# A change to a kernel

A Trainium2 kernel in raw Bass. Each change is traced through the code before it is run; then its result is given, and at the end why.

## The inputs

The reference program's inputs, by name, type and shape:

~~~text
x: float32 [100000, 64]
src: int32 [25000]
dst: int32 [25000]
edge_attr_32: float32 [25000, 32]
L0_gnn_W1: float32 [64, 128]
L0_gnn_b1: float32 [128]
L0_gnn_W2: float32 [128, 64]
L0_gnn_b2: float32 [64]
L1_gnn_W1: float32 [5, 64, 128]
L1_gnn_b1: float32 [5, 128]
L1_gnn_W2: float32 [5, 128, 64]
L1_gnn_b2: float32 [5, 64]
L1_gnn_We1: float32 [5, 32, 64]
L1_gnn_be1: float32 [5, 64]
L1_gnn_We2: float32 [5, 64, 64]
L1_gnn_be2: float32 [5, 64]
L1_gnn_res_w: float32 [5]
L1_gnn_dot_scale: float32 [5]
L1_gnn_ln_g: float32 [5, 64]
L1_gnn_ln_b: float32 [5, 64]
~~~

## The kernel

This version passes the check below. Parts that the changes do not touch are left out, as marked.

~~~python
import concourse.bass as bass
from concourse import mybir
from contextlib import ExitStack, contextmanager
fp32 = mybir.dt.float32
i32 = mybir.dt.int32
ALU = mybir.AluOpType
ACT = mybir.ActivationFunctionType
AX = mybir.AxisListType
N = 100000
E = 25000
F = 64
HID = 128
EF = 32
L = 5
# ... lines 15 to 17 left out
P = 128
ET = 8
BE = ET * P
BODIES = -(-E // BE)
EP = BODIES * BE
# ... lines 23 to 30 left out
FULL = N // (P * NB)
# ... lines 32 to 35 left out
W1_C, W2_C, E1_C, E2_C, G_C, B_C, BIAS_C = 0, 128, 192, 320, 448, 512, 576
WC = BIAS_C + 4
CREDIT = 4
class Body:
# ... lines 40 to 46 left out
    def at(self, back, skip=0):
# ... lines 48 to 52 left out
    def of(self, d):
# ... lines 54 to 62 left out
def staged(eng, count, *stages, layer=0):
    top = max(ahead for ahead, _ in stages)
    def beside(c, j, lo, hi):
        bodies = {}
        for ahead, step in stages:
            if lo <= c + ahead < hi:
                if ahead not in bodies:
                    bodies[ahead] = Body(eng, c + ahead, j, count, layer)
                step(bodies[ahead])
    turns = (count - top) // 4
    for c in range(-top, 0):
        beside(c, 0, 0, count)
    with eng.Fori(0, turns) as j:
        for c in range(4):
            beside(c, j, 0, count)
    for c in range(count - 4 * turns):
        beside(c, turns, 0, count - 4 * turns)
# ... lines 80 to 86 left out
def norm_stats(nc, dve, t, s, b, of, g0, g1, np_=P):
    for g in range(g0, g1):
        last = nc.vector.bn_stats(t["st"][0:np_, g, :], of[0:np_, g, :])
    return last
def norm_moments(nc, dve, t, s, b, G, np_=P):
# ... lines 92 to 97 left out
    nc.vector.scalar_tensor_tensor(t["d2"][0:np_, 0:G], t["df"][0:np_, 0:G], 0.25, t["df"][0:np_, 0:G], ALU.mult, ALU.mult).then_inc(s["dsq"], 1)
    dve.wait_ge(s["dsq"], b.now)
    nc.vector.scalar_tensor_tensor(t["var"][0:np_, 0:G], t["m2"][0:np_, 0:G], 1.0 / F, t["d2"][0:np_, 0:G], ALU.mult, ALU.add).then_inc(s["var"], 1)
def norm_rstd(nc, act, t, s, b, G, epsc, np_=P):
# ... lines 102 to 104 left out
    nc.scalar.activation(t["rs"][0:np_, 0:G], t["ln"][0:np_, 0:G], ACT.Exp, scale=-0.5).then_inc(s["rstd"], 1)
# ... lines 106 to 111 left out
def gnn_kernel(nc, x, src, dst, ea, l0w1, l0b1, l0w2, l0b2, w1, b1, w2, b2, we1, be1, we2, be2,
               res_w, dot_scale, ln_g, ln_b, out):
    def dram(name, shape, dt):
        return nc.dram_tensor(name, shape, dt, kind="Internal").ap()
    agg_d = dram("agg_d", (N + P, F), fp32)
    x1_d = dram("x1_d", (N, F), fp32)
    map_d = dram("map_d", (N, 1), i32)
    src_d = dram("src_d", (EP + 2,), i32)
    dst_d = dram("dst_d", (EP + 2,), i32)
    ea_d = dram("ea_d", (EP, EF), fp32)
# ... lines 122 to 127 left out
    with ctx:
        def sb(name, shape, dt=fp32):
            return ctx.enter_context(nc.sbuf_tensor(name, shape, dt))
        def pool_sem(name):
            return ctx.enter_context(nc.semaphore(name))
        ident = sb("ident", [P, P])
        cen = sb("cen", [P, P])
        avg = sb("avg", [P, P])
        ceng = sb("ceng", [P, L, P])
        cenb = sb("cenb", [P, L])
        gcol = sb("gcol", [P, L])
        bcol = sb("bcol", [P, L])
        b20 = sb("b20", [P, 1])
# ... lines 141 to 144 left out
        w10 = sb("w10", [P, HID])
        w20 = sb("w20", [P, F])
        b10 = sb("b10", [P, 1])
        wall = sb("wall", [P, L, WC])
        wcur = sb("wcur", [P, WC])
        rd = sb("rd", [P, 2, L])
        rds = sb("rds", [P, L])
# ... lines 152 to 154 left out
        srcf = sb("srcf", [P, TILES])
        rowi = sb("rowi", [P, TILES], i32)
        pidx = sb("pidx", [P, 2, TILES], i32)
# ... lines 158 to 163 stand in the diff
        layers(nc, locals())
@contextmanager
def semaphores(nc, prefix, clear=True):
    mine = []
    with ExitStack() as held:
        def sem(name):
            mine.append(held.enter_context(nc.semaphore(prefix + name)))
            return mine[-1]
        yield sem
        if clear:
            with nc.Block() as block:
                @block.sync
                def _(sp):
                    for k in mine:
# ... lines 178 to 184 stand in the diff
    CH = 1280
    with semaphores(nc, "") as sem, ExitStack() as ctx:
        def sb(name, shape, dt=fp32):
            return ctx.enter_context(nc.sbuf_tensor(name, shape, dt))
        mapfill = sb("mapfill", [CP, N // CP], i32)
# ... lines 190 to 205 left out
        s_ranki = sb("s_ranki", [P, 1], i32)
        s_listi = sb("s_listi", [P, 1], i32)
        s_srci = sb("s_srci", [P, 1], i32)
# ... lines 209 to 228 stand in the diff
        keys_in, tile_in, moved = (v["pool_sem"](k) for k in ("keys_in", "tile_in", "moved"))
        block = ctx.enter_context(nc.Block())
        @block.sync
        def _(sp):
            sp.dma_start(dst_d[1:E + 1].rearrange("(a b) -> a b", a=8), dst.rearrange("(a b) -> a b", a=8)).then_inc(copied, 16)
            sp.dma_start(src_d[1:E + 1].rearrange("(a b) -> a b", a=8), src.rearrange("(a b) -> a b", a=8)).then_inc(copied, 16)
            sp.dma_start(ea_d[0:E, :].rearrange("(a b) f -> a (b f)", a=100), ea.rearrange("(a b) f -> a (b f)", a=100)).then_inc(copied, 16)
            sp.wait_ge(filled, 1)
            sp.dma_start(dst_d[E + 1:EP + 2].rearrange("(a b) -> a b", a=1), v_pad := padi[0:1, :]).then_inc(padded, 16)
            sp.dma_start(src_d[E + 1:EP + 2].rearrange("(a b) -> a b", a=1), v_pad).then_inc(padded, 16)
            sp.dma_start(dst_d[0:1].rearrange("(a b) -> a b", a=1), prec[:]).then_inc(padded, 16)
            sp.dma_start(src_d[0:1].rearrange("(a b) -> a b", a=1), prec[:]).then_inc(padded, 16)
            sp.wait_ge(filled, 2)
# ... lines 242 to 280 stand in the diff
            nc.gpsimd.memset(v["tril"][:], 1.0).then_inc(base_made, 1)
            pool.wait_ge(base_made, 1)
            nc.gpsimd.affine_select(out=ident[:], in_=ident[:], compare_op=ALU.not_equal, fill=1.0, base=0,
# ... lines 284 to 286 left out
            nc.gpsimd.iota(v["spare"][:], pattern=[[1, 1]], base=N, channel_multiplier=1, allow_small_or_imprecise_dtypes=True)
# ... lines 288 to 290 left out
            nc.gpsimd.memset(v["onesc"][:], 1.0).then_inc(base_made, 1)
            pool.wait_ge(flag_set, 1)
            unsorted = pool.value_load(unsorted_i[0:1, 0:1], min_val=0, max_val=P)
            with pool.If(unsorted > 0):
                pool.dma_start(allkeys[:], dst_d[1:EP + 1].rearrange("(o e) -> o e", o=1).to_broadcast([P, EP])).then_inc(keys_in, 16)
# ... lines 296 to 299 left out
                def move(lo, n, np_):
# ... lines 301 to 306 left out
                    for to, at, of in ((dst_d.rearrange("(e o) -> e o", o=1), s_listi, s_dsti),
                                       (src_d.rearrange("(e o) -> e o", o=1), s_listi, s_srci), (ea_d, s_ranki, s_ea)):
                        pool.indirect_dma_start(out=to, out_offset=bass.IndirectOffsetOnAxis(ap=at[0:np_, 0:1], axis=0),
                                                in_=of[0:np_, :], in_offset=None).then_inc(moved, 16)
# ... lines 311 to 315 left out
        @block.vector
        def _(dve):
            chain = [0]
            def link(ins):
                chain[0] += 1
                ins.then_inc(dchain, 1)
                dve.wait_ge(dchain, chain[0])
            link(nc.vector.memset(avg[:], 0.0))
            nc.vector.memset(avg[0:F, 0:F], 1.0 / F)
            nc.vector.memset(avg[F:P, F:P], 1.0 / F)
            nc.vector.memset(padi[:], PADV)
# ... lines 327 to 352 stand in the diff
                dve.wait_ge(keys_in, 16)
                dve.wait_ge(iotas, 1)
                def rank(t, n, np_):
# ... lines 356 to 359 left out
                    dve.drain()
                    with dve.Fori(0, EP // CH) as c:
# ... lines 362 to 364 left out
                        dve.drain()
                        nc.vector.scalar_tensor_tensor(s_eq[0:np_, :], iotaf[0:np_, :], s_edge[0:np_, 0:1], s_eq[0:np_, :],
                                                       ALU.is_lt, ALU.mult)
                        dve.drain()
                        nc.vector.tensor_tensor(s_lt[0:np_, :], s_lt[0:np_, :], s_eq[0:np_, :], ALU.add)
                        nc.vector.tensor_scalar(s_edge[:], s_edge[:], float(CH), None, ALU.subtract)
                        dve.drain()
                        nc.vector.tensor_reduce(s_sum[0:np_, :], s_lt[0:np_, :], AX.X, ALU.add)
                        dve.drain()
                        nc.vector.tensor_tensor(s_rank[0:np_, :], s_rank[0:np_, :], s_sum[0:np_, :], ALU.add)
                        dve.drain()
# ... lines 376 to 381 left out
        @block.tensor
        def _(pe):
# ... lines 384 to 399 stand in the diff
        raw = {k: sb(f"raw_{k}", [HT, 2, P], i32) for k in ("src", "cur", "prv", "nxt")}
        rowf = {k: sb(f"rowf_{k}", [HT, 2, P]) for k in ("src", "dst", "last", "eq", "flag")}
        srcbc = sb("srcbc", [P, 2, BE], i32)
        ean = sb("ean", [P, 2, ET, EF])
        eat = sb("eat", [2 * EF, 2, GRP])
        G = sb("fs_G", [P, 2, ET, F])
        H = sb("fs_H", [P, ET, F])
        eq = sb("fs_eq", [P, ET, P])
        junk = sb("fs_junk", [P, ET, P])
        sums = sb("fs_sums", [P, 2, ET, F])
        sc = sb("fs_sc", [P, ET])
        cnt = sb("fs_cnt", [P, ET])
        okm = sb("fs_okm", [P, ET])
        first = sb("fs_first", [P, ET])
# ... lines 414 to 428 stand in the diff
        src_in = [sem("src_in0"), sem("src_in1")]
        ea_in = [sem("ea_in0"), sem("ea_in1")]
        eat_out = [sem("eat_out0"), sem("eat_out1")]
        gathered = [v["pool_sem"](f"gathered{u}") for u in (0, 1)]
        one_added = [v["pool_sem"](f"one_added{k}") for k in range(ET)]
# ... lines 434 to 438 left out
        block = ctx.enter_context(nc.Block())
        ea_v = ea_d.rearrange("(b a k p) f -> b a k p f", a=2, k=ET // 2, p=P)
        @block.sync
        def _(sp):
            for k in body_sems:
                sp.sem_inc(s[k], CREDIT)
            for h in (0, 1):
                lo, hi = h * EP // 2, (h + 1) * EP // 2
                for k, of, o in (("src", src_d, 1), ("cur", dst_d, 1), ("prv", dst_d, 0), ("nxt", dst_d, 2)):
                    sp.dma_start(raw[k][:, h, :], of[lo + o:hi + o].rearrange("(q j) -> q j", j=P)).then_inc(raw_in, 16)
            sp.dma_start(eat_d[0], flags[0:2 * EF, 0:GRP]).then_inc(eat_out[0], 16)
# ... lines 450 to 462 stand in the diff
                             fv[:, a, :, :].to_broadcast([F, BODIES, GRP])).then_inc(flags_in, 16)
            def load(b):
                sp.wait_ge(s["eqs"], b.older)
                sp.dma_start(srcbc[:, b.u, :], src_d[bass.ds(b.i * BE + 1, BE)].rearrange("(o e) -> o e", o=1).to_broadcast([P, BE])).then_inc(src_in[b.u], 16)
                sp.wait_ge(s["ea_turned"], b.older)
                for a in (0, 1):
                    sp.dma_start(ean[:, b.u].rearrange("p (k a) f -> p a k f", a=2)[:, a],
                                 ea_d[bass.ds(b.i * BE + a * GRP, GRP), :].rearrange("(k p) f -> p k f", p=P)).then_inc(ea_in[b.u], 16)
# ... lines 471 to 477 stand in the diff
        def _(pool):
            pool.wait_ge(lists, 1)
            pool.wait_ge(g_clear, 1)
            def ready(b):
                pool.wait_ge(s["act_in"], b.older)
                nc.gpsimd.tensor_copy(gi[:, b.u, :], dsti[:, bass.ds(b.i * ET, ET)]).then_inc(s["copied"], 1)
                wait_apart(pool, passed, (s["copied"], b.now))
            def ready_to_add(b):
                pool.wait_ge(agg_zeroed, 16 * CLEARS)
                wait_apart(pool, passed, (s["addrs"], b.now), (s["summed"], b.now))
            def add_one(k):
                def step(b):
                    pool.indirect_dma_start(out=agg_d, out_offset=bass.IndirectOffsetOnAxis(ap=addi[:, b.u, k:k + 1], axis=0),
                                            in_=sums[:, b.u, k, :], in_offset=None, compute_op=ALU.add).then_inc(one_added[k], 16)
                return step
            def gather_one(k):
                def step(b):
                    pool.indirect_dma_start(out=G[:, b.u, k, :], out_offset=None, in_=x,
                                            in_offset=bass.IndirectOffsetOnAxis(ap=gi[:, b.u, k:k + 1], axis=0),
                                            bounds_check=N - 1, oob_is_err=False).then_inc(gathered[b.u], 16)
                return step
            def landed(k):
                def step(b):
                    wait_apart(pool, passed, (one_added[k], b.value("adds", (b.i + 1) * 16)))
                return step
            def all_added(b):
                pool.sem_inc(s["added"], 1)
            steps = [(2, ready), (0, ready_to_add)]
            for k in range(ET):
                steps += [(0, add_one(k)), (2, gather_one(k)), (0, landed(k))]
# ... lines 508 to 513 stand in the diff
                act.wait_ge(eat_out[b.u], b.in2())
                nc.scalar.copy(eat[:, b.u, :], PS[3][0:2 * EF, 0:GRP]).then_inc(s["eat_set"], 1)
                norm_rstd(nc, act, t, s, b, ET, epsc)
                act.wait_ge(s["eat_set"], b.now)
                act.dma_start(eat_d[bass.ds(b.i, 1)].rearrange("o f c -> (o f) c"), eat[:, b.u, :]).then_inc(eat_out[b.u], 16)
            def back(b):
                act.wait_ge(s["selected"], b.now)
                act.wait_ge(s["added"], b.older)
                nc.scalar.copy(sums[:, b.u].rearrange("p k f -> p (k f)"), PS[4][:]).then_inc(s["summed"], 1)
            staged(act, BODIES, (0, back), (1, front))
            act.wait_ge(eat_out[0], 16 * ((BODIES + 1) // 2 + 1))
            act.wait_ge(eat_out[1], 16 * (BODIES // 2 + 1))
        @block.vector
        def _(dve):
            chain = [0]
            def link(ins):
# ... lines 530 to 536 stand in the diff
            nc.vector.tensor_copy(rowf["dst"][:], raw["cur"][:])
            nc.vector.tensor_tensor(rowf["flag"][:], raw["cur"][:], raw["prv"][:], ALU.is_equal)
            link(nc.vector.tensor_tensor(rowf["eq"][:], raw["cur"][:], raw["nxt"][:], ALU.is_equal))
            link(nc.vector.scalar_tensor_tensor(rowf["last"][:], rowf["eq"][:], float(FAR), rowf["dst"][:], ALU.mult, ALU.add))
            nc.vector.memset(junk[:], 0.0).then_inc(dchain, 1)
            chain[0] += 1
            dve.wait_ge(turned, 1)
            for to, n in ((srci, 0), (srcf, 0), (dsti, 1), (lasti, 2)):
                nb = BODIES
                last = nc.vector.tensor_copy(to[:].rearrange("p (b k a) -> p b a k", b=nb, a=2),
                                             PS[n][:, 0:TILES].rearrange("p (b a k) -> p b a k", b=nb, a=2))
            last.then_inc(lists, 1)
            dve.wait_ge(lists, 1)
            def front(b):
# ... lines 551 to 559 left out
                for k in range(ET):
                    last = nc.vector.tensor_tensor_reduce(out=junk[:, k, :], in0=eq[:, k, :], in1=tril[:], scale=1.0, scalar=0.0,
                                                          op0=ALU.mult, op1=ALU.add, accum_out=cnt[:, k:k + 1])
                last.then_inc(s["cnts"], 1)
                nc.vector.tensor_scalar(okm[:], sc[:], float(N), None, ALU.is_lt).then_inc(s["oks"], 1)
                dve.wait_ge(s["cnts"], b.now)
                dve.wait_ge(s["oks"], b.now)
                nc.vector.scalar_tensor_tensor(first[:], cnt[:], 0.5, okm[:], ALU.is_lt, ALU.mult).then_inc(s["firsts"], 1)
                dve.wait_ge(s["firsts"], b.now)
                nc.vector.scalar_tensor_tensor(rel[:], sc[:], spare[:, 0:1], first[:], ALU.subtract, ALU.mult).then_inc(s["rels"], 1)
# ... lines 570 to 574 left out
                norm_moments(nc, dve, t, s, b, ET)
                nc.vector.scalar_tensor_tensor(t["ctr"][:], over(t["tw"][:], F), -0.5, G[:, b.u], ALU.mult, ALU.add).then_inc(s["centred"], 1)
                dve.wait_ge(s["centred"], b.now)
# ... lines 578 to 583 stand in the diff
            for n, k in enumerate(("src", "dst", "last")):
                for h in (0, 1):
                    last = nc.tensor.transpose(PS[n][:, h * HT:(h + 1) * HT], rowf[k][:, h, :], ident[0:HT, 0:HT])
            last.then_inc(turned, 1)
            def front(b):
                wait_apart(pe, pe_passed, (ea_in[b.u], b.in2(2)), (s["eat_set"], b.prev))
                for k in range(ET // 2):
                    last = nc.tensor.transpose(PS[3][0:2 * EF, k * P:(k + 1) * P],
                                               ean[:, b.u, 2 * k:2 * k + 2, :].rearrange("p a f -> p (a f)"), ident[:])
                last.then_inc(s["ea_turned"], 1)
            def back(b):
                pe.wait_ge(s["act_in"], b.now)
                pe.wait_ge(s["summed"], b.prev)
                for k in range(ET):
# ... lines 598 to 603 stand in the diff
    srci, lasti, rowi, pidx, PS, PS2 = (v[k] for k in ("srci", "lasti", "rowi", "pidx", "PS", "PS2"))
    BN = P * NB
    BLK = FULL + 1
    with semaphores(nc, "fm_") as sem, ExitStack() as ctx:
        def sb(name, shape, dt=fp32):
            return ctx.enter_context(nc.sbuf_tensor(name, shape, dt))
# ... lines 610 to 615 left out
        R = sb("fm_R", [P, 2, 512])
# ... lines 617 to 622 left out
        mapped = [v["pool_sem"](f"mapped{u}") for u in (0, 1)]
        looked = [v["pool_sem"](f"fm_looked{u}") for u in (0, 1)]
        body_sems = NORM_SEMS + ("act_in", "with_sums", "turned", "turned_set", "hidden", "hidden_set", "mlp", "out_set", "natural", "sum_set")
# ... lines 626 to 630 left out
        block = ctx.enter_context(nc.Block())
        def rows(b):
            if isinstance(b.i, int) and b.i == FULL:
                return slice(FULL * BN, N), TAIL
            return bass.ds(b.i * BN, BN), P
        def nparts(b):
            return TAIL if isinstance(b.i, int) and b.i == FULL else P
        @block.sync
        def _(sp):
            for k in s.values():
                sp.sem_inc(k, CREDIT)
            def load(b):
                r, n = rows(b)
                sp.wait_ge(s["sum_set"], b.oldest)
                sp.dma_start(X[0:n, b.w], x[r, :].rearrange("(p g) f -> p g f", g=NB)).then_inc(x_in[b.w], 16)
                sp.dma_start(A[0:n, b.w], agg_d[r, :].rearrange("(p g) f -> p g f", g=NB)).then_inc(x_in[b.w], 16)
            def store(b):
                r, n = rows(b)
                sp.wait_ge(s["sum_set"], b.now)
                sp.dma_start(x1_d[r, :].rearrange("(p g) f -> p g f", g=NB), Y[0:n, b.u]).then_inc(y_out[b.u], 16)
            sp.wait_ge(yclear, 1)
# ... lines 652 to 658 stand in the diff
        def _(dve):
            nc.vector.memset(Y[:], 0.0).then_inc(yclear, 1)
            def front(b):
                n = nparts(b)
                dve.wait_ge(x_in[b.w], b.in4(2))
# ... lines 664 to 669 stand in the diff
            def add_sums(b):
                n = nparts(b)
                dve.wait_ge(s["act_in"], b.now)
                dve.wait_ge(s["turned"], b.prev)
                nc.vector.tensor_tensor(HA[0:n], H[0:n], A[0:n, b.w], ALU.add).then_inc(s["with_sums"], 1)
            def back(b):
                n = nparts(b)
                dve.wait_ge(s["natural"], b.now)
# ... lines 678 to 684 stand in the diff
                pool.wait_ge(s["map_sent"], b.older)
                nc.gpsimd.tensor_copy(pi[:, b.u, :], lasti[:, bass.ds(b.i * ET, ET)])
                nc.gpsimd.tensor_copy(pv[:, b.u, :], rowi[:, bass.ds(b.i * ET, ET)]).then_inc(s["map_idx"], 1)
                wait_apart(pool, passed, (s["map_idx"], b.now))
                for k in range(ET):
                    pool.indirect_dma_start(out=map_d, out_offset=bass.IndirectOffsetOnAxis(ap=pi[:, b.u, k:k + 1], axis=0),
                                            in_=pv[:, b.u, k:k + 1], in_offset=None,
                                            bounds_check=N - 1, oob_is_err=False).then_inc(mapped[b.u], 16)
            def filled(b):
                pool.wait_ge(mapped[b.u], b.in2(ET))
                pool.sem_inc(s["map_sent"], 1)
            def look(b):
                pool.wait_ge(s["looked_set"], b.older)
                nc.gpsimd.tensor_copy(pi[:, b.u, :], srci[:, bass.ds(b.i * ET, ET)])
                nc.gpsimd.memset(pv[:, b.u, :], FAR).then_inc(s["look_idx"], 1)
                wait_apart(pool, passed, (s["look_idx"], b.now))
                for k in range(ET):
                    pool.indirect_dma_start(out=pv[:, b.u, k:k + 1], out_offset=None, in_=map_d,
                                            in_offset=bass.IndirectOffsetOnAxis(ap=pi[:, b.u, k:k + 1], axis=0),
                                            bounds_check=N - 1, oob_is_err=False).then_inc(looked[b.u], 16)
            def found(b):
                pool.wait_ge(looked[b.u], b.in2(ET))
                nc.gpsimd.tensor_copy(pidx[:, 0, bass.ds(b.i * ET, ET)], pv[:, b.u, :]).then_inc(s["looked_set"], 1)
            staged(pool, BODIES, (1, fill_map), (0, filled))
            staged(pool, BODIES, (1, look), (0, found))
        @block.scalar
        def _(act):
            nc.scalar.preload_act_table_set(ACT_SET)
            def rstd(b):
                norm_rstd(nc, act, t, s, b, NB, epsc, nparts(b))
            def turned(b):
                n = nparts(b)
                act.wait_ge(s["turned"], b.now)
                act.wait_ge(s["hidden"], b.prev)
                nc.scalar.copy(HT_[:, 0:4 * n], PS[0][:, 0:4 * n]).then_inc(s["turned_set"], 1)
            def back(b):
                n = nparts(b)
                act.wait_ge(s["hidden"], b.now)
                act.wait_ge(s["mlp"], b.prev)
                nc.scalar.activation(R[:, :, 0:4 * n], PS2[:].rearrange("p (a c) -> p a c", a=2)[:, :, 0:4 * n], ACT.Relu,
                                     bias=b10[:, 0:1]).then_inc(s["hidden_set"], 1)
            def out_turned(b):
                n = nparts(b)
# ... lines 728 to 734 stand in the diff
                n = nparts(b)
                pe.wait_ge(s["with_sums"], b.now)
                pe.wait_ge(s["turned_set"], b.prev)
                for k in range(NB // 2):
                    last = nc.tensor.transpose(PS[0][:, k * n:(k + 1) * n],
                                               HA[0:n, 2 * k:2 * k + 2, :].rearrange("p a f -> p (a f)"), ident[0:n, 0:n])
                last.then_inc(s["turned"], 1)
            def up(b):
                n = nparts(b)
                pe.wait_ge(s["turned_set"], b.now)
                pe.wait_ge(s["hidden_set"], b.prev)
                for a in (0, 1):
                    last = nc.tensor.matmul(PS2[:, a * 512:a * 512 + 4 * n], w10[a * F:(a + 1) * F, :],
                                            HT_[a * F:(a + 1) * F, 0:4 * n], start=True, stop=True)
                last.then_inc(s["hidden"], 1)
            def back(b):
                n = nparts(b)
# ... lines 752 to 764 left out
def layers(nc, v):
    x1_d, map_d, st_d, st_rows, xd_d, eat_d, out = (v[k] for k in ("x1_d", "map_d", "st_d", "st_rows", "xd_d", "eat_d", "out"))
    ident, cen, avg, ceng, cenb, epsc, gcol, bcol = (v[k] for k in ("ident", "cen", "avg", "ceng", "cenb", "epsc", "gcol", "bcol"))
    wall, wcur, flags, srci, dsti, lasti, pidx = (v[k] for k in ("wall", "wcur", "flags", "srci", "dsti", "lasti", "pidx"))
    PS, PS2 = v["PS"], v["PS2"]
    NORMS = L + 1
    S2 = 2 * ET
    with semaphores(nc, "ly_", clear=False) as sem, ExitStack() as ctx:
        def sb(name, shape, dt=fp32):
            return ctx.enter_context(nc.sbuf_tensor("ly_" + name, shape, dt))
# ... lines 775 to 799 left out
        x1_in = [v["pool_sem"](f"x1_in{w}") for w in range(4)]
        xd_out = [sem(f"xd_out{w}") for w in range(4)]
        st_in = [sem(f"st_in{w}") for w in range(4)]
        looked = [v["pool_sem"](f"looked{w}") for w in range(4)]
# ... lines 804 to 806 left out
        scattered = [v["pool_sem"](f"scattered{u}") for u in (0, 1)]
        xn_in = [sem(f"xn_in{w}") for w in range(4)]
        on_out = [sem("on_out0"), sem("on_out1")]
        edge_sems = ("idx", "turned", "xt", "e_up", "e1", "e1_leaky", "hidden", "hb", "hb_leaky", "e_down", "e2", "mlp", "msg", "scan_a",
# ... lines 811 to 815 left out
        norm_sems = tuple((k, q) for q in range(NORMS) for k in ("centred", "squared", "var", "log", "rstd", "normed"))
# ... lines 817 to 829 left out
        block = ctx.enter_context(nc.Block())
# ... lines 831 to 844 left out
        def _(sp):
# ... lines 846 to 867 left out
            def load_targets(b):
                sp.wait_ge(sl["gone"], b.at(2, L - 1))
# ... lines 870 to 890 left out
        def _(pool):
# ... lines 892 to 896 left out
            def gather_x1(b):
                wait_apart(pool, passed, (s["idx"], b.now), (xd_out[b.w], b.in4()))
                for k in range(S2):
                    pool.indirect_dma_start(out=X1[:, b.w, k, :], out_offset=None, in_=x1_d,
                                            in_offset=bass.IndirectOffsetOnAxis(ap=gi[:, b.w, k:k + 1], axis=0),
                                            bounds_check=N - 1, oob_is_err=False).then_inc(x1_in[b.w], 16)
            def idx(b):
                pool.wait_ge(s["turned"], b.oldest)
# ... lines 905 to 913 left out
            def scatter(b):
                wait_apart(pool, passed, (sl["idx"], b.at(0, L - 1)), (sl["final"], b.at(0, L - 1)))
                for k in range(ET):
                    pool.indirect_dma_start(out=out, out_offset=bass.IndirectOffsetOnAxis(ap=li[:, b.u, k:k + 1], axis=0),
                                            in_=XD[:, b.u, k, :], in_offset=None,
                                            bounds_check=N - 1, oob_is_err=False).then_inc(scattered[b.u], 16)
            def scattered_all(b):
                pool.wait_ge(scattered[b.u], b.in2(ET, skip=L - 1))
                pool.sem_inc(sl["gone"], 1)
            def begin(l):
                pool.wait_ge(weights, l + 1)
                if isinstance(l, int):
                    for u in (0, 1):
                        pool.wait_ge(on_out[u], 16 * (L - 1) * ((BODIES + 1 - u) // 2) + 16)
# ... lines 928 to 930 left out
        def _(pe):
            def turn(ready):
                def step(b):
# ... lines 934 to 938 left out
                    last.then_inc(s["turned"], 1)
# ... lines 940 to 942 left out
            def e_up(b):
                pe.wait_ge(ea_in[b.w], b.in4())
                pe.wait_ge(s["xt"], b.prev)
                nc.tensor.matmul(EDGE_IN[:], wcur[0:2 * EF, E1_C:E1_C + HID], EAT[:, b.w, :], start=True, stop=True).then_inc(s["e_up"], 1)
# ... lines 947 to 953 left out
            def e_down(b):
                pe.wait_ge(s["e1_leaky"], b.now)
                nc.tensor.matmul(EDGE_IN[:], wcur[:, E2_C:E2_C + HID], E1[:], start=True, stop=True).then_inc(s["e_down"], 1)
# ... lines 957 to 962 left out
            def shift_a(b):
                wait_apart(pe, pe_passed, (s["scan_a"], b.now))
                nc.tensor.matmul(EDGE_OUT[F:P, 0:1], ident[0:F, 0:F], AG[0:F, GRP - 1:GRP], start=True, stop=True).then_inc(s["shift_a"], 1)
            def shift_b(b):
                wait_apart(pe, pe_passed, (s["scan_b"], b.now))
                nc.tensor.matmul(EDGE_OUT[0:F, 0:1], ident[F:P, F:P], AG[F:P, GRP - 1:GRP], start=True, stop=True).then_inc(s["shift_b"], 1)
            def turn_back(b):
# ... lines 970 to 972 left out
                last.then_inc(s["back"], 1)
            def n_in(b):
                pe.wait_ge(xn_in[b.w], b.in4())
                pe.wait_ge(sn[("normed", 4)], b.of(AHEAD[4] - AHEAD[0] - 1))
# ... lines 977 to 990 left out
            def n_v(q):
                def step(b):
                    pe.wait_ge(sn[("squared", q)], b.now)
                    pe.wait_ge(*bank_free(q, b, "log"))
                    if q == CHAIN_STEPS[0][0]:
                        pe.wait_ge(sn["sum"], b.of(AHEAD[NORMS - 1] - AHEAD[q] - 1))
# ... lines 997 to 1014 left out
        def _(act):
# ... lines 1016 to 1036 left out
            def rstd(G):
# ... lines 1038 to 1068 left out
        def _(dve):
# ... lines 1070 to 1115 left out
            def add_sums(b):
# ... lines 1117 to 1187 left out
def kernel(**inputs):
# ... lines 1189 to 1194 left out
    for name in _INS:
        a = _np.ascontiguousarray(inputs[name])
        arrays[f"in_{name}_dram"] = a
        args.append(nc.dram_tensor(f"in_{name}_dram", a.shape, _mybir.dt.from_np(a.dtype), kind="ExternalInput").ap())
    for i, (shape, dtype) in enumerate(_OUTS):
        dt = _mybir.dt.from_np(_np.dtype(dtype))
        args.append(nc.dram_tensor(f"out_{i}_dram", shape, dt, kind="ExternalOutput").ap())
# ... lines 1202 to 1205 left out
~~~

## The check

Each version is built for the chip and then run in the instruction-level simulator with its race detector on. The run must end, and the outputs must be finite and agree with the reference within bounds. A version can fail by a data race, a semaphore race, a deadlock, NaN or inf, wrong values, a read of memory that it has not written, or a refusal by the build. The simulator fills memory that was never written with NaN and refuses most reads of bytes that still belong to an earlier tile. The race detector takes semaphore waits and drains, with what follows from them, as order. Queue order serves between TensorE's matmuls and transposes, except in the row-tile case below; on another engine it does not order a compute instruction's write after an earlier compute instruction's read, whatever the distance. It also counts as data races, when nothing orders them, two engines on one PSUM bank and 32-partition quadrant, reads included; two matmuls from different row tiles of one tiling mode into one bank and quadrant; and two Pool instructions in which different Q7 cores both read or both write the same 16 partitions, the cores being counted from each operand's start partition. A wait on an engine's compute instruction covers its earlier compute instructions. Most reads of SBUF or PSUM bytes last written under another tensor's name are refused, padding included.

## Change 1, to the kernel above

~~~diff
--- before.py
+++ after.py
@@ -158,6 +158,8 @@
         flags = sb("flags", [P, BODIES * GRP])
         PS = [ctx.enter_context(nc.psum_tensor(f"bank{i}", [P, 512], fp32)) for i in range(6)]
         PS2 = ctx.enter_context(nc.psum_tensor("banks67", [P, 1024], fp32))
+        agg_zeroed = pool_sem("agg_zeroed")
+        CLEARS = 16
         setup_edges(nc, locals())
         first_sums(nc, locals())
         first_mlp(nc, locals())
@@ -178,7 +180,7 @@
                         sp.sem_clear(k)
 def setup_edges(nc, v):
     src, dst, ea = v["src"], v["dst"], v["ea"]
-    src_d, dst_d, ea_d, map_d = (v[k] for k in ("src_d", "dst_d", "ea_d", "map_d"))
+    src_d, dst_d, ea_d, agg_d, map_d = (v[k] for k in ("src_d", "dst_d", "ea_d", "agg_d", "map_d"))
     ident, cen, avg, ceng, cenb = (v[k] for k in ("ident", "cen", "avg", "ceng", "cenb"))
     gcol, bcol, wall, wcur, rd, rds = (v[k] for k in ("gcol", "bcol", "wall", "wcur", "rd", "rds"))
     flags, PS, PS2 = v["flags"], v["PS"], v["PS2"]
@@ -209,20 +211,15 @@
         s_dsti = sb("s_dsti", [P, 1], i32)
         s_ea = sb("s_ea", [P, EF])
         filled = sem("filled")
-        weights_in = sem("weights_in")
         zeroed = sem("zeroed")
         padded = sem("padded")
         copied = sem("copied")
         rows_in = sem("rows_in")
-        wzero = sem("wzero")
         base_made = sem("base_made")
         dchain = sem("dchain")
         over = sem("over")
         total = sem("total")
         flag_set = sem("flag_set")
-        cenb_mm = sem("cenb_mm")
-        cen_set = sem("cen_set")
-        setup_done = sem("setup_done")
         iotas = sem("iotas")
         passed = sem("pool_passed")
         ranked = sem("ranked")
@@ -242,39 +239,14 @@
             sp.dma_start(ea_d[E:EP, :].rearrange("(a b) f -> a (b f)", a=100), flags[0:100, 0:(EP - E) // 100 * EF]).then_inc(zeroed, 16)
             sp.wait_ge(copied, 48)
             sp.wait_ge(padded, 64)
+            agg_v = agg_d.rearrange("a f -> (a f)").rearrange("(c p b) -> c p b", c=v["CLEARS"], p=P)
             for h in (0, 1):
                 sp.dma_start(cur[:, h, :], dst_d[1 + h * EP // 2:1 + (h + 1) * EP // 2].rearrange("(q j) -> q j", j=P)).then_inc(rows_in, 16)
                 sp.dma_start(prv[:, h, :], dst_d[h * EP // 2:(h + 1) * EP // 2].rearrange("(q j) -> q j", j=P)).then_inc(rows_in, 16)
             sp.dma_start(map_d.rearrange("(p b) o -> p (b o)", p=CP), mapfill[:]).then_inc(zeroed, 16)
+            for c in range(v["CLEARS"]):
+                sp.dma_start(agg_v[c], flags[:, 0:agg_v.shape[2]]).then_inc(v["agg_zeroed"], 16)
             sp.wait_ge(zeroed, 32)
-        @block.scalar
-        def _(act):
-            loads = [(v["w10"][0:F, :], v["l0w1"]), (v["w10"][F:P, :], v["l0w1"]), (v["w20"][:], v["l0w2"]),
-                     (v["b10"][:], v["l0b1"].rearrange("(p o) -> p o", o=1)),
-                     (rd[:, 0, :], v["res_w"].rearrange("(o l) -> o l", o=1).to_broadcast([P, L])),
-                     (rd[:, 1, :], v["dot_scale"].rearrange("(o l) -> o l", o=1).to_broadcast([P, L]))]
-            for h in (0, 1):
-                loads.append((v["b20"][h * F:(h + 1) * F, :], v["l0b2"].rearrange("(p o) -> p o", o=1)))
-                for l in range(L):
-                    loads.append((gcol[h * F:(h + 1) * F, l:l + 1], v["ln_g"][l].rearrange("(p o) -> p o", o=1)))
-                    loads.append((bcol[h * F:(h + 1) * F, l:l + 1], v["ln_b"][l].rearrange("(p o) -> p o", o=1)))
-            act.wait_ge(wzero, 1)
-            for l in range(L):
-                t = wall[:, l, :]
-                for h in (0, 1):
-                    loads.append((t[h * F:(h + 1) * F, W1_C:W1_C + HID], v["w1"][l]))
-                    loads.append((t[h * EF:(h + 1) * EF, E1_C + h * F:E1_C + (h + 1) * F], v["we1"][l]))
-                    loads.append((t[h * F:(h + 1) * F, E2_C + h * F:E2_C + (h + 1) * F], v["we2"][l]))
-                    for c, b in ((1, v["be1"]), (2, v["b2"]), (3, v["be2"])):
-                        loads.append((t[h * F:(h + 1) * F, BIAS_C + c:BIAS_C + c + 1], b[l].rearrange("(p o) -> p o", o=1)))
-                loads.append((t[:, BIAS_C:BIAS_C + 1], v["b1"][l].rearrange("(p o) -> p o", o=1)))
-                loads.append((t[:, W2_C:W2_C + F], v["w2"][l]))
-                loads.append((t[:, G_C:G_C + F], v["ln_g"][l:l + 1, :].to_broadcast([P, F])))
-                loads.append((t[:, B_C:B_C + F], v["ln_b"][l:l + 1, :].to_broadcast([P, F])))
-            for to, of in loads:
-                act.dma_start(to, of).then_inc(weights_in, 16)
-            act.wait_ge(weights_in, 16 * len(loads))
-            act.drain().then_inc(setup_done, 1)
         @block.gpsimd
         def _(pool):
             nc.gpsimd.memset(ident[:], 0.0)
@@ -327,26 +299,14 @@
             nc.vector.memset(prec[:], -1).then_inc(filled, 1)
             nc.vector.memset(mapfill[:], FAR)
             nc.vector.memset(flags[:], 0.0).then_inc(filled, 1)
-            nc.vector.memset(wall[:], 0.0).then_inc(wzero, 1)
+            link(nc.vector.memset(wall[:], 0.0))
+            dve.wait_ge(base_made, 2)
+            link(nc.vector.tensor_tensor(cen[:], ident[:], avg[:], ALU.subtract))
             dve.wait_ge(rows_in, 64)
             link(nc.vector.tensor_tensor(gt[:], prv[:].rearrange("q h j -> q (h j)"), cur[:].rearrange("q h j -> q (h j)"), ALU.is_gt))
-            dve.wait_ge(base_made, 2)
             nc.vector.tensor_reduce(gtm[:], gt[:], AX.X, ALU.max).then_inc(over, 1)
             dve.wait_ge(total, 1)
             nc.vector.tensor_copy(unsorted_i[:], PS[0][0:1, 0:1]).then_inc(flag_set, 1)
-            nc.vector.tensor_tensor(cen[:], ident[:], avg[:], ALU.subtract).then_inc(cen_set, 1)
-            dve.wait_ge(cen_set, 1)
-            dve.wait_ge(setup_done, 1)
-            for l in range(L):
-                nc.vector.tensor_scalar(ceng[:, l, :], cen[:], gcol[:, l:l + 1], None, ALU.mult)
-            link(nc.vector.tensor_tensor(rds[:], rd[:, 0, :], rd[:, 1, :], ALU.mult))
-            for l in range(L):
-                nc.vector.tensor_scalar(wall[:, l, E2_C:E2_C + HID], wall[:, l, E2_C:E2_C + HID], rds[:, l:l + 1], None, ALU.mult)
-                last = nc.vector.tensor_scalar(wall[:, l, BIAS_C + 3:BIAS_C + 4], wall[:, l, BIAS_C + 3:BIAS_C + 4], rds[:, l:l + 1], None, ALU.mult)
-            link(last)
-            nc.vector.tensor_copy(wcur[:], wall[:, 0, :])
-            dve.wait_ge(cenb_mm, 1)
-            link(nc.vector.tensor_copy(cenb[:], PS[1][:, 0:L]))
             dve.wait_ge(flag_set, 1)
             unsorted = dve.value_load(unsorted_i[0:1, 0:1], min_val=0, max_val=P)
             with dve.If(unsorted > 0):
@@ -384,16 +344,41 @@
             pe.wait_ge(over, 1)
             pe.wait_ge(base_made, 2)
             nc.tensor.matmul(PS[0][0:1, 0:1], gtm[:, 0:1], v["onesc"][0:HT, 0:1], start=True, stop=True).then_inc(total, 1)
-            pe.wait_ge(cen_set, 1)
-            pe.wait_ge(setup_done, 1)
-            nc.tensor.matmul(PS[1][:, 0:L], cen[:], bcol[:], start=True, stop=True).then_inc(cenb_mm, 1)
+def load_weights(act, v, weights_in):
+    rd, gcol, bcol, wall = (v[k] for k in ("rd", "gcol", "bcol", "wall"))
+    loads = [(v["w10"][0:F, :], v["l0w1"]), (v["w10"][F:P, :], v["l0w1"]), (v["w20"][:], v["l0w2"]),
+             (v["b10"][:], v["l0b1"].rearrange("(p o) -> p o", o=1)),
+             (rd[:, 0, :], v["res_w"].rearrange("(o l) -> o l", o=1).to_broadcast([P, L])),
+             (rd[:, 1, :], v["dot_scale"].rearrange("(o l) -> o l", o=1).to_broadcast([P, L]))]
+    for h in (0, 1):
+        loads.append((v["b20"][h * F:(h + 1) * F, :], v["l0b2"].rearrange("(p o) -> p o", o=1)))
+        for l in range(L):
+            loads.append((gcol[h * F:(h + 1) * F, l:l + 1], v["ln_g"][l].rearrange("(p o) -> p o", o=1)))
+            loads.append((bcol[h * F:(h + 1) * F, l:l + 1], v["ln_b"][l].rearrange("(p o) -> p o", o=1)))
+    for l in range(L):
+        t = wall[:, l, :]
+        for h in (0, 1):
+            loads.append((t[h * F:(h + 1) * F, W1_C:W1_C + HID], v["w1"][l]))
+            loads.append((t[h * EF:(h + 1) * EF, E1_C + h * F:E1_C + (h + 1) * F], v["we1"][l]))
+            loads.append((t[h * F:(h + 1) * F, E2_C + h * F:E2_C + (h + 1) * F], v["we2"][l]))
+            for c, b in ((1, v["be1"]), (2, v["b2"]), (3, v["be2"])):
+                loads.append((t[h * F:(h + 1) * F, BIAS_C + c:BIAS_C + c + 1], b[l].rearrange("(p o) -> p o", o=1)))
+        loads.append((t[:, BIAS_C:BIAS_C + 1], v["b1"][l].rearrange("(p o) -> p o", o=1)))
+        loads.append((t[:, W2_C:W2_C + F], v["w2"][l]))
+        loads.append((t[:, G_C:G_C + F], v["ln_g"][l:l + 1, :].to_broadcast([P, F])))
+        loads.append((t[:, B_C:B_C + F], v["ln_b"][l:l + 1, :].to_broadcast([P, F])))
+    for to, of in loads:
+        act.dma_start(to, of).then_inc(weights_in, 16)
+    return len(loads)
 def first_sums(nc, v):
     x, agg_d, st_d, src_d, dst_d, ea_d, eat_d, flag_d = (v[k] for k in ("x", "agg_d", "st_d", "src_d", "dst_d", "ea_d", "eat_d", "flag_d"))
     ident, tril, spare, epsc, flags = (v[k] for k in ("ident", "tril", "spare", "epsc", "flags"))
+    cen, ceng, cenb, gcol, bcol, wall, wcur, rd, rds = (v[k] for k in ("cen", "ceng", "cenb", "gcol", "bcol", "wall", "wcur", "rd", "rds"))
     dsti, srci, lasti, srcf = (v[k] for k in ("dsti", "srci", "lasti", "srcf"))
     PS = v["PS"]
-    CLEARS = 16
-    AW = (N + P) * F // CLEARS // P
+    agg_zeroed = v["agg_zeroed"]
+    CLEARS = v["CLEARS"]
+    LOADS = 8 + 4 * L + L * (2 * 6 + 4)
     with semaphores(nc, "fs_") as sem, ExitStack() as ctx:
         def sb(name, shape, dt=fp32):
             return ctx.enter_context(nc.sbuf_tensor(name, shape, dt))
@@ -414,15 +399,14 @@
         rel = sb("fs_rel", [P, ET])
         addi = sb("fs_addi", [P, 2, ET], i32)
         gi = sb("fs_gi", [P, 2, ET], i32)
-        zeros = sb("fs_zeros", [P, AW])
         t = norm_tiles(sb, ET, "fs")
         raw_in = sem("raw_in")
         cast = sem("cast")
         dchain = sem("dchain")
         turned = sem("turned")
         lists = sem("lists")
-        zeros_set = sem("zeros_set")
-        agg_zeroed = sem("agg_zeroed")
+        weights_in = sem("weights_in")
+        cenb_mm = sem("cenb_mm")
         st_zeroed = sem("st_zeroed")
         flags_out = sem("flags_out")
         flags_in = sem("flags_in")
@@ -450,13 +434,10 @@
             sp.wait_ge(eat_out[0], 16)
             sp.dma_start(eat_d[1], flags[0:2 * EF, 0:GRP]).then_inc(eat_out[1], 16)
             sp.wait_ge(eat_out[1], 16)
-            sp.wait_ge(zeros_set, 1)
-            agg_v = agg_d.rearrange("a f -> (a f)").rearrange("(c p b) -> c p b", c=CLEARS, p=P)
-            for c in range(CLEARS):
-                sp.dma_start(agg_v[c], zeros[:]).then_inc(agg_zeroed, 16)
             sp.wait_ge(dchain, 3)
             sp.dma_start(flag_d.rearrange("(h q j) -> q h j", h=2, j=P), rowf["flag"][:]).then_inc(flags_out, 16)
             sp.wait_ge(flags_out, 16)
+            sp.wait_ge(agg_zeroed, 16 * CLEARS)
             fv = flag_d.rearrange("(o b a c) -> o a b c", o=1, a=2, c=GRP)
             for a in (0, 1):
                 sp.dma_start(flags[a * F:(a + 1) * F, :].rearrange("p (b c) -> p b c", c=GRP),
@@ -471,7 +452,7 @@
             staged(sp, BODIES, (1, load))
             st_v = st_d[BODIES * P:, :].rearrange("(c p) f -> c p f", p=P)
             for c in range(BODIES):
-                sp.dma_start(st_v[c], zeros[:, 0:2 * ET * F]).then_inc(st_zeroed, 16)
+                sp.dma_start(st_v[c], junk[:].rearrange("p k j -> p (k j)")).then_inc(st_zeroed, 16)
             sp.wait_ge(flags_in, 32)
             sp.wait_ge(st_zeroed, 16 * BODIES)
         @block.gpsimd
@@ -508,6 +489,7 @@
             staged(pool, BODIES, *steps, (0, all_added))
         @block.scalar
         def _(act):
+            assert load_weights(act, v, weights_in) == LOADS
             nc.scalar.preload_act_table_set(ACT_SET)
             def front(b):
                 act.wait_ge(s["ea_turned"], b.now)
@@ -530,7 +512,6 @@
                 chain[0] += 1
                 ins.then_inc(dchain, 1)
                 dve.wait_ge(dchain, chain[0])
-            nc.vector.memset(zeros[:], 0.0).then_inc(zeros_set, 1)
             nc.vector.memset(G[:], 0.0).then_inc(g_clear, 1)
             dve.wait_ge(raw_in, 128)
             nc.vector.tensor_copy(rowf["src"][:], raw["src"][:])
@@ -578,6 +559,17 @@
                 dve.wait_ge(s["rstd"], b.now)
                 nc.vector.scalar_tensor_tensor(H[:], t["ctr"][:], 0.0, over(t["rs"][:], F), ALU.max, ALU.mult).then_inc(s["act_in"], 1)
             staged(dve, BODIES, (1, front))
+            dve.wait_ge(weights_in, 16 * LOADS)
+            for l in range(L):
+                nc.vector.tensor_scalar(ceng[:, l, :], cen[:], gcol[:, l:l + 1], None, ALU.mult)
+            link(nc.vector.tensor_tensor(rds[:], rd[:, 0, :], rd[:, 1, :], ALU.mult))
+            for l in range(L):
+                nc.vector.tensor_scalar(wall[:, l, E2_C:E2_C + HID], wall[:, l, E2_C:E2_C + HID], rds[:, l:l + 1], None, ALU.mult)
+                last = nc.vector.tensor_scalar(wall[:, l, BIAS_C + 3:BIAS_C + 4], wall[:, l, BIAS_C + 3:BIAS_C + 4], rds[:, l:l + 1], None, ALU.mult)
+            link(last)
+            nc.vector.tensor_copy(wcur[:], wall[:, 0, :])
+            dve.wait_ge(cenb_mm, 1)
+            nc.vector.tensor_copy(cenb[:], PS[5][:, 0:L])
         @block.tensor
         def _(pe):
             pe.wait_ge(dchain, 2)
@@ -598,6 +590,8 @@
                     last = nc.tensor.matmul(PS[4][:, k * F:(k + 1) * F], eq[:, k, :], H[:, k, :], start=True, stop=True)
                 last.then_inc(s["selected"], 1)
             staged(pe, BODIES, (0, back), (1, front))
+            pe.wait_ge(weights_in, 16 * LOADS)
+            nc.tensor.matmul(PS[5][:, 0:L], cen[:], bcol[:], start=True, stop=True).then_inc(cenb_mm, 1)
 def first_mlp(nc, v):
     x, agg_d, map_d, x1_d = (v[k] for k in ("x", "agg_d", "map_d", "x1_d"))
     ident, epsc, w10, w20, b10, b20 = (v[k] for k in ("ident", "epsc", "w10", "w20", "b10", "b20"))
@@ -652,7 +646,7 @@
             for u in (0, 1):
                 sp.dma_start(x1_d[u * BN:(u + 1) * BN, :].rearrange("(p g) f -> p g f", g=NB), Y[:, u]).then_inc(y_out[u], 16)
                 sp.wait_ge(y_out[u], 16)
-            staged(sp, BLK, (3, load), (0, store))
+            staged(sp, BLK, (0, store), (4, load))
             sp.wait_ge(y_out[0], 16 * (BLK // 2 + 1))
             sp.wait_ge(y_out[1], 16 * (BLK // 2 + 1))
         @block.vector
@@ -664,6 +658,8 @@
                 norm_stats(nc, dve, t, s, b, X[:, b.w], 0, NB, n).then_inc(s["stats"], 1)
                 norm_moments(nc, dve, t, s, b, NB, n)
                 nc.vector.scalar_tensor_tensor(t["ctr"][0:n], over(t["tw"][0:n], F), -0.5, X[0:n, b.w], ALU.mult, ALU.add).then_inc(s["centred"], 1)
+            def relu_norm(b):
+                n = nparts(b)
                 dve.wait_ge(s["centred"], b.now)
                 dve.wait_ge(s["rstd"], b.now)
                 nc.vector.scalar_tensor_tensor(H[0:n], t["ctr"][0:n], 0.0, over(t["rs"][0:n], F), ALU.max, ALU.mult).then_inc(s["act_in"], 1)
@@ -678,7 +674,7 @@
                 dve.wait_ge(y_out[b.u], b.in2())
                 nc.vector.tensor_tensor(Y[0:n, b.u].rearrange("p g f -> p (g f)"), PS[3][0:n, :],
                                         X[0:n, b.w].rearrange("p g f -> p (g f)"), ALU.add).then_inc(s["sum_set"], 1)
-            staged(dve, BLK, (2, front), (0, back), (2, add_sums))
+            staged(dve, BLK, (2, relu_norm), (0, back), (2, add_sums), (3, front))
         @block.gpsimd
         def _(pool):
             def fill_map(b):
@@ -728,7 +724,7 @@
                 act.wait_ge(s["mlp"], b.now)
                 act.wait_ge(s["natural"], b.prev)
                 nc.scalar.activation(OT[:, 0:4 * n], PS[2][:, 0:4 * n], ACT.Identity, bias=b20[:, 0:1]).then_inc(s["out_set"], 1)
-            staged(act, BLK, (0, back), (1, turned), (2, rstd), (0, out_turned))
+            staged(act, BLK, (0, back), (1, turned), (0, out_turned), (3, rstd))
         @block.tensor
         def _(pe):
             def turn(b):
~~~

### Trace

1. The hunks, in order.
- Kernel body: `agg_zeroed` becomes a pool semaphore, `CLEARS = 16`.
- `setup_edges`: `weights_in`, `wzero`, `cenb_mm`, `cen_set`, `setup_done` go. SP clears `agg_d` from `flags`. The scalar weight loads, the derived weights on Vector and the PS[1] matmul leave. The `wall` memset and `cen` use `link`.
- `load_weights` is a helper; `first_sums` gets `LOADS`, drops `zeros`, `zeros_set` and its own clear.
- SP waits for `agg_zeroed` before filling `flags`; the `st_v` clears now read `junk`.
- Scalar loads the weights in `first_sums`; Vector derives `ceng`, `rds`, `wall`, `wcur`, `cenb` after its bodies; PE uses PS[5].
- `first_mlp`: load goes 4 ahead after store, `front` is split into `front` at 3 and `relu_norm` at 2, `rstd` goes to 3.

2. Shape and source of the `agg_d` clear. (100000 + 128) * 64 = 6408192 elements; over 16 and 128 that is 3129 per partition. BODIES = ceil(25000/1024) = 25. `flags` is `BODIES * GRP` wide; `eat` holds four 128-column transposes, so GRP is 512 and the width 12800. The slice 0:3129 fits. SP passed `sp.wait_ge(filled, 2)`, whose increment sits on `memset(flags[:], 0.0)`, so zeros are present under that name.

3. Can the clear be overtaken by the next writer of `flags` or by the adds? In `first_sums` SP has `sp.wait_ge(agg_zeroed, 16 * CLEARS)`, 256, before the DMA into `flags`. Pool has the same wait in `ready_to_add`. All 16 DMAs must have landed for 256. The semaphore is not in the set cleared after setup, and nothing else is printed that increments it. Closed.

4. Derived constants in setup. `cen` reads `avg`, whose last two memsets precede the linked `wall` memset; that wait covers them. `ident` comes from Pool before the `onesc` memset that brings `base_made` to 2, and Vector waits for 2. `gt` is linked before `tensor_reduce`. The weight DMAs land in `wall` in the following block, after the linked memset. Sound.

5. Does LOADS agree with the list? The first six, plus 2 * (1 + 2 * 5) = 22, give 28; each layer adds 2 * 6 + 4 = 16, so 80. The total is 108, and `8 + 4 * L + L * 16` = 8 + 20 + 80 = 108. Vector and PE wait for 16 * 108. Vector's link counts in `first_sums` go 1, 2, 3 (the `junk` memset), then 4 and 5; SP's wait for 3 and PE's for 2 keep their meaning. PS[5] has no other printed user in this phase, and `cenb_mm` orders the copy after the matmul. The operands are legal.

6. Who owns `junk`? It is [128, 8, 128] fp32, so its flattened width is 1024 = `2 * ET * F`, matching the old `zeros[:, 0:2 * ET * F]`. The first writer is `nc.vector.memset(junk[:], 0.0).then_inc(dchain, 1)`, and SP passed `dchain` 3 earlier. But `front` on Vector has `tensor_tensor_reduce(out=junk[:, k, :], in0=eq[:, k, :], in1=tril[:], ...)` for k = 0 to 7 in every body. Is the SP read ordered against those writes?

7. SP by hand. `staged(sp, BODIES, (1, load))` runs load(0) to load(24), then the 25 `st_v` DMAs. Load(24) waits `s["eqs"], b.older` and `s["ea_turned"], b.older`, that is, for earlier bodies, since `b.now` would wait on data which this load itself supplies. After issuing load(24), SP goes straight to `sp.dma_start(st_v[0], junk...)`. There is no wait between.

8. Vector at that moment. Front(24) needs the `srcbc` slot that load(24) has just begun to fill, to build `eq`; its eight writes of `junk` come after. Thus the DMA reads of `junk` and the Vector writes for body 24 (and possibly for 23) overlap in the order graph. Could Vector wait for the reads? `st_zeroed` is waited on only by SP at the end in the printed lines. Lines 551 to 559 are left out, but a wait there for `st_zeroed` on SP's late DMAs would not fit bodies that run long before. Could SP wait for the last `cnts`? The printed code between the loads and the clears has no such wait. The pair is unordered: SP's DMA reading `junk`, Vector writing it.

9. Contents too: even with order, `junk` after a body is `eq * tril`, with ones where keys match, not zeros. The rows `st_d[BODIES * P:]` would receive nonzero or mixed data. This fault is finite, and comes behind the race.

10. `first_mlp` buffers. BLK = 97 + 1 = 98. On SP, turn c does store(c), which waits `sum_set` of c, then load(c + 4), whose slot w equals that of c and which waits `sum_set` of c. On the first trips, loads 0 to 3 use four slots. SP makes 23 turns of 4, and its last looped load is 88 + 3 + 4 = 95; bodies 96 and 97 fall in the unrolled tail, where `b.i` is an integer and 97 selects TAIL. Good.

11. `first_mlp` order. On Vector, relu_norm(c + 2) reads `ctr` and `rs`, then front(c + 3) rewrites `ctr` after `norm_moments`, whose own waits on later increments cover the earlier read. Scalar's rstd(c + 3) follows `var` of c + 3, issued after relu_norm(c + 2), so `rs` is safe. Is there a cycle? Vector's back(c) needs out_turned(c), which precedes rstd(c + 3) on Scalar; relu_norm(c + 2) needs rstd from the preceding turn. No cycle appears.

12. Weighing. The clears, the weight counts and the new pipeline close. The `junk` read by SP against `tensor_tensor_reduce` for body 24 stays open on every schedule, because no semaphore links them; wrong clear values come second. The forecast is a data race on `junk`.

Verdict before the run: it fails with a data race (chance of passing: 4 in 100).

### Result

The version failed with a data race.

~~~text
RaceCondition: Single-core race (core 0)
READ(fs_junk) without proper synchronization with prior op WRITE(fs_junk) which is DVE instruction #1001, but this READ is only synchronized with DVE instructions through #1000. The current op is SDMA packets on HWDGE queue of SP (qSPDynamicHW) engines 0,1,2,3,4,5,6,7,8,9,10,11,12,13,14,15 (#117 on engine 0).
Prior Instruction I-1643 : DVE TENSOR_TENSOR_REDUCE wait:S[fs_eqs]>=R[DVE_tmp_1625] out=[dt.float32@fs_junk_set:[[1024, 128], [1, 128]], dt.float32@fs_cnt_set:[[8, 128], [1, 1]]] in=[dt.float32@fs_eq_set:[[1024, 128], [1, 128]], dt.float32@tril_set:[[128, 128], [1, 128]], 0, 1] isa_opcode=174 verify=True op_name=TENSOR_TENSOR_REDUCE rd1_en=True subdim=0 shape=CustomDveShape.TTSS imm2=0.0 row=1 perf_max=0 stateful=False 
Current Instruction I-488 :  SP DMACopy out=[dt.float32@st_d_set+3276800:[[1024, 128], [1, 1024]]] in=[dt.float32@fs_junk_set:[[1024, 128], [1, 1024]]] queue=qSPDynamicHW mode=Copy oob_is_err=True cce_op=AluOpType.bypass single_packet=False ant_dge_precooked=True  update:S[fs_st_zeroed]+=16
~~~

## Trying a fix

Steps 6 to 8 found it: queue DMA #117 reads `fs_junk` knowing DVE only through #1000, while DVE #1001 is the `TENSOR_TENSOR_REDUCE`. Step 9 adds wrong contents: ordering the DMAs after the reduces would still not leave zeros in those rows of `st_d`. The clears need a stable zero source: `flags`, before its fill.

~~~diff
--- before.py
+++ after.py
@@ -438,4 +438,8 @@
             sp.dma_start(flag_d.rearrange("(h q j) -> q h j", h=2, j=P), rowf["flag"][:]).then_inc(flags_out, 16)
             sp.wait_ge(flags_out, 16)
+            st_v = st_d[BODIES * P:, :].rearrange("(c p) f -> c p f", p=P)
+            for c in range(BODIES):
+                sp.dma_start(st_v[c], flags[:, 0:2 * ET * F]).then_inc(st_zeroed, 16)
+            sp.wait_ge(st_zeroed, 16 * BODIES)
             sp.wait_ge(agg_zeroed, 16 * CLEARS)
             fv = flag_d.rearrange("(o b a c) -> o a b c", o=1, a=2, c=GRP)
@@ -451,9 +455,5 @@
                                  ea_d[bass.ds(b.i * BE + a * GRP, GRP), :].rearrange("(k p) f -> p k f", p=P)).then_inc(ea_in[b.u], 16)
             staged(sp, BODIES, (1, load))
-            st_v = st_d[BODIES * P:, :].rearrange("(c p) f -> c p f", p=P)
-            for c in range(BODIES):
-                sp.dma_start(st_v[c], junk[:].rearrange("p k j -> p (k j)")).then_inc(st_zeroed, 16)
             sp.wait_ge(flags_in, 32)
-            sp.wait_ge(st_zeroed, 16 * BODIES)
         @block.gpsimd
         def _(pool):
~~~

SP now reads 1024 of the 12800 zero columns of `flags`, and waits for 16 * 25 = 400 on `st_zeroed` before the DMA that overwrites them. No late read of `junk` remains, no tile is added, and the wait depends only on issued DMAs, so no cycle forms. The remaining risk is a fault that the race hid, in the moved weights, PS[5] or the left-out lines of `first_mlp`. Chance of passing: 82 in 100.

The patched version passed the check.

The pass bears out that no later writer reaches the source of the `st_d` clears before they land; the patched version was not run on a chip. It cures both the race and the wrong contents, since `flags` still holds zeros there. It gives up an overlap: the 25 clears must land before `flags` is filled, and so no longer run beside the last bodies. No run tested a hunk alone.

## Why change 1 failed

The deciding rule comes from the check's terms: only semaphore waits and drains, with what follows from them, order a DMA's read against a Vector write. Before the change a separate `zeros` tile, written once and guarded by `zeros_set`, was the source, so no later write could meet the read.

A chip is not protected either: DMA and Vector run apart, and `junk` holds `eq * tril` products by then, so `st_d` could receive nonzeros. What reads those rows of `st_d` stands in left-out lines.

The trace in hindsight. Steps 6 to 8 decided it and reached the real cause.

Step 8 is incomplete: it names body 24 "(and possibly for 23)", while the bound at DVE #1000 and the reduce's wait on `fs_eqs` make body 22's reduces the likely first pair. That reading rests on the left-out `Body` lines. Step 8 also had to argue around left-out lines 551 to 559; the message shows only that its own pair, the first `st_v` DMA and DVE #1001, is unordered.

The second fault, in step 9, was not run separately. The patched version lacks it, since its clears read `flags` while it is still zero. Its pass supports the weight move, the early `agg_d` clear and the new `first_mlp` staging in the simulator, as parts of one version.

To carry over. When a DMA source moves from a dedicated constant tile to a scratch tile, list every later writer of the scratch, not just its first memset, and check both that waits or drains order them with the DMA and that the contents are still the constant.
